# A change to a kernel

A Trainium2 kernel in raw Bass. Each change is traced through the code before it is run; then its result is given, and at the end why.

## The inputs

From the reference program:

~~~python
kernel_name = 'mk_prb_d1_jaxref_r8_a6d265'
~~~

The reference program's inputs, by name, type and shape:

~~~text
L0_attn_x: float32 [16, 256, 128]
L0_attn_Wq: float32 [128, 128]
L0_attn_bq: float32 [128]
L0_attn_Wl: float32 [128, 32]
L0_attn_bl: float32 [32]
L0_attn_Wk: float32 [32, 128]
L0_attn_bk: float32 [128]
L0_attn_Wv: float32 [32, 128]
L0_attn_bv: float32 [128]
L0_attn_Wo: float32 [128, 128]
L0_attn_bo: float32 [128]
L0_ffn_Wq: float32 [128, 256]
L0_ffn_bq: float32 [256]
L0_ffn_bn_gamma: float32 [32]
L0_ffn_bn_beta: float32 [32]
L0_ffn_sub_key0: float32 [32, 16]
L0_ffn_sub_key1: float32 [32, 16]
L0_ffn_expert_down: float32 [128, 128]
L0_ffn_expert_up: float32 [128, 128]
~~~

## The kernel

This version passes the check below. Parts that the changes do not touch are left out, as marked.

~~~python
from contextlib import ExitStack
import numpy as np
import concourse.bass as bass
from concourse import mybir
F32 = mybir.dt.float32
BF16 = mybir.dt.bfloat16
ALU = mybir.AluOpType
ACT = mybir.ActivationFunctionType
AX = mybir.AxisListType.X
P = 128
NEG = -1.0e20
C_ID, C_SEL, C_AVG, C_GRP = 0, 128, 164, 292
C_END = C_GRP + 248
def constants():
    c = np.zeros((P, C_END), np.float32)
    p = np.arange(P)
    c[p, C_ID + p] = 1.0
    for col in range(4):
        for r in range(9):
            c[32 * col + r, C_SEL + 18 * (col % 2) + 9 * (col // 2) + r] = 1.0
    c[:, C_AVG:C_AVG + P] = (p[:, None] % 32 == p[None, :] % 32) / 8.0
    c[p, C_GRP + 120 + p // 16] = 1.0
    return c
def program(nc, x, Wq, bq, Wl, bl, Wk, bk, Wv, bv, Wo, bo,
            fWq, fbq, gamma, beta, key0, key1, down, up, const, scratch, out):
    B, S, D = x.shape
    T = B * S
    NT = T // P
    CH = 512
    NC = T // CH
    TC = CH // P
    BT = S // P
    L = Wl.shape[1]
    H, DH = 16, 8
    NPAIR = H // 2
    SCALE = float(DH) ** -0.5
    VC = DH + 1
    FH, FQ = 8, 32
    G = 2 * FH
    NK = 32
    TOP = 4
    KP = NK + TOP
    E = down.shape[0]
    TERMS = 6
    ROWS = TERMS * DH
    PARTS = 3
    RUNS = (((0, 0, 3), (3, 0, 1), (4, 0, 2)),
            ((0, 0, 2), (2, 0, 3), (5, 0, 1)))
    RING = 4
    LAG = 11
    LN_EPS, BN_EPS, NORM_EPS = 1e-5, 1e-5, 1e-12
# ... lines 52 to 54 left out
    with ctx:
        def sb(name, shape, dt=F32):
            return ctx.enter_context(nc.sbuf_tensor(name, shape, dt))
        def sem(name):
            return ctx.enter_context(nc.semaphore(name))
# ... lines 60 to 68 left out
        fwq_sb = sb("fwq_sb", [P, 2 * P]); down_sb = sb("down_sb", [P, D]); up_sb = sb("up_sb", [P, D])
# ... lines 70 to 74 left out
        keys_n = sb("keys_n", [NK, 2, 3])
        keys_rep = sb("keys_rep", [NK, 4, 2, 16])
        kblk = sb("kblk", [P, 8, NK])
        x_sb = sb("x_sb", [P, NT, D])
        xnT = sb("xnT", [P, T])
        gT = xnT
        st6 = sb("st6", [P, NT, 6]); mv = sb("mv", [P, NT, 2])
        ve = sb("ve", [P, NT]); sd = sb("sd", [P, NT]); rs = sb('rs', [P, NT])
        nm = ve
# ... lines 84 to 87 left out
        fqT = sb("fqT", [P, 2, T])
        rn_t = sb("rn_t", [P, CH]); rn = sb("rn", [P, NT, G])
        QS = sb("QS", [P, RING, 2, NPAIR, S], BF16)
        KS = sb("KS", [P, RING, NPAIR, S], BF16)
# ... lines 92 to 95 left out
        xn_sb = Eb[:, 0, :].rearrange("p (a t d) -> p a t d", a=2, t=TC)
# ... lines 97 to 102 left out
        NH = BT * FH
        s_sb = sb("s_sb", [P, NH, 2, KP]); r_sb = sb("r_sb", [P, NH, KP])
        top8 = sb("top8", [P, NH, 2, 8]); top4 = sb("top4", [P, NH, 8])
        ZW = NK + 3 * TOP
# ... lines 107 to 109 left out
        ties = sb("ties", [P, NH, 6]); rank = sb("rank", [P, 4, NH, TOP])
        p0 = sb("p0", [P, NH, TOP]); p0s = sb("p0s", [P, NH, 2]); p0r = sb("p0r", [P, 3, NH])
        dd = sb("dd", [P, NH]); a0 = sb("a0", [P, NH, TOP])
        prod = sb("prod", [P, BT, FH, TOP, NK])
        wgT = sb("wgT", [P, S])
        bank = [ctx.enter_context(nc.psum_tensor(f"bank{i}", [P, 512], F32)) for i in range(4)]
        SJ = [ctx.enter_context(nc.psum_tensor(f"SJ{i}", [P, 1024], F32)) for i in range(2)]
        SI = [bank[0][:, :], bank[1][:, :]]
        psO, psM = bank[2][:, :], bank[3][:, :]
        psF = SI
        psX = [psO, SJ[1][:, 512:1024]]
        psQ, psK, psV, psW = SJ[0][:, 0:512], SJ[0][:, 512:1024], SJ[1][:, 0:512], psM
        psN = psO
        psG = [SJ[1][:, 0:512], SJ[1][:, 512:1024]]
        names = ("w0 w w2 stats aggr var std rstd nm xn xT xnT q q_ev k k_ev v v_ev f f_ev f_st "
                 "hi_q hi_k r_q r_k mid_q mid_k lo_q lo_k spill0 spill1 kn1 kn2 kn3 kn4 kn5 krep kmm kblk dT downT "
                 "bn ba bb bc bd g g_ev ff sq n2 n2s n2c rn n2r rnT bb1 wl wl_ev wkv wkv_ev vone kone qzero pad identb "
                 "si mx mh ms mt mt_ev mrow sj ex pv o_ev ct rd on onp onT y fin st0 st1 "
                 "fs fs_ev t8 t4 mr z ze es fd fe cmp c2 tie rk sel p0 ps p1 p2 dd fa rest pr wt wg xb").split()
        s = {n: sem("s_" + n) for n in names}
        s_x = [sem(f"s_x{c}") for c in range(NC)]
        s_load = [sem(f"s_load{i}") for i in range(RING)]
        block = ctx.enter_context(nc.Block())
        NSLOT = NPAIR * B + LAG + 6
        def col(v):
            return v.rearrange("(p a) -> p a", a=1)
        def four(v):
            return col(v).unsqueeze(0).to_broadcast([4, FQ, 1])
        W0LOADS = [(cst[:, :], const), (fwq_sb[:, :], fWq)]
        WLOADS = [(wl_sb[:, :], Wl), (wq_sb[:, :], Wq), (wkv_in[:, 0, :], Wk),
# ... lines 140 to 147 left out
        NSPILL = 2 * PARTS
        NLOAD = 2 * sum(len(runs) for runs in RUNS)
        @block.sync
        def _(sp):
            for c in range(NC):
                sp.dma_start(x_sb[:, TC * c:TC * (c + 1), :], xt[:, TC * c:TC * (c + 1), :]).then_inc(s_x[c], 16)
                if c == 1:
                    for dst, src in W0LOADS:
                        sp.dma_start(dst, src).then_inc(s["w0"], 16)
                    for dst, src in WLOADS:
                        sp.dma_start(dst, src).then_inc(s["w"], 16)
            for dst, src in W2LOADS:
                sp.dma_start(dst, src).then_inc(s["w2"], 16)
            def spill(c):
                for t in range(2):
                    sp.wait_ge(s["lo_q" if t == 0 else "lo_k"], c + 1)
                    for part in range(PARTS):
                        sp.dma_start(scratch[t, c, :, part],
                                     parts[:, c % 2, t, part, :]).then_inc(s[f"spill{c % 2}"], 16)
            def store(b):
                sp.wait_ge(s["fin"], b + 1)
                sp.dma_start(ot[:, BT * b:BT * (b + 1), :], ysb[:, b % 2, :, :]).then_inc(s[f"st{b % 2}"], 16)
            def load(b):
                c, o = b // 2, (b % 2) * S
                sp.wait_ge(s[f"spill{c % 2}"], 16 * NSPILL * (c // 2 + 1))
                if b >= RING:
                    sp.wait_ge(s["sj"], NPAIR * (b - RING + 1))
                for e in range(2):
                    for t, dst in ((0, QS[:, b % RING, e]), (1, KS[:, b % RING])):
                        for term, part, length in RUNS[t]:
                            r0 = 64 * e + DH * term
                            src = scratch[t, c, NPAIR * e:NPAIR * (e + 1), part:part + length].rearrange("r a d n -> (a d) r n")
                            sp.dma_start(dst[r0:r0 + DH * length], src[:, :, o:o + S]).then_inc(s_load[b % RING], 16)
            def max_rows(b):
                sp.wait_ge(s["mt_ev"], b + 1)
                for e in range(2):
                    for part in range(2):
                        src = (e * 2 + part) * NPAIR
                        r0 = 64 * e + ROWS + part
                        sp.dma_start(QS[r0:r0 + 1, b % RING, e, :, :], mT[src:src + NPAIR, :]).then_inc(s["mrow"], 16)
            sp.wait_ge(s["kone"], 1)
            sp.wait_ge(s["qzero"], 1)
            spill(0)
            load(0)
            load(1)
            for c in range(1, NC):
                spill(c)
            load(2)
            for it in range(1, B + 4):
                if it <= B:
                    max_rows(it - 1)
                if it + 2 < B:
                    load(it + 2)
                if it >= 4:
                    store(it - 4)
            for e in range(2):
                sp.wait_ge(s[f"st{e}"], 16 * B // 2)
        @block.scalar
        def _(act):
            A = nc.scalar.activation
            def qkv(c):
                act.wait_ge(s["v"], c + 1)
                act.wait_ge(s["vone"], 1)
                A(vhat[:, TC * c * H * VC:TC * (c + 1) * H * VC].rearrange("p (n v) -> p n v", v=VC)[:, :, 0:DH],
                  psV.rearrange("p (n v) -> p n v", v=DH), ACT.Copy).then_inc(s["v_ev"], 1)
                if c >= 2:
                    act.wait_ge(s[f"spill{c % 2}"], 16 * NSPILL * (c // 2))
                for t, nm in enumerate(("q", "k")):
                    act.wait_ge(s[nm + "_ev"], c + 1)
                    A(parts[:, c % 2, t, 0, :], q32[:, t, :], ACT.Copy).then_inc(s["hi_" + nm], 1)
                for t, nm in enumerate(("q", "k")):
                    act.wait_ge(s["r_" + nm], c + 1)
                    A(parts[:, c % 2, t, 1, :], r32[:, t, :], ACT.Copy).then_inc(s["mid_" + nm], 1)
            for c in range(NC + 3):
                if c < NC:
                    act.wait_ge(s["var"], c + 1)
                    A(sd[:, TC * c:TC * (c + 1)], ve[:, TC * c:TC * (c + 1)], ACT.Sqrt).then_inc(s["std"], 1)
                if 1 <= c <= NC:
                    act.wait_ge(s["xT"], c)
                    A(xnT[:, (c - 1) * CH:c * CH], psX[(c - 1) % 2], ACT.Copy).then_inc(s["xnT"], 1)
                if c < NC:
                    act.wait_ge(s["nm"], c + 1)
                    for n in range(TC * c, TC * (c + 1)):
                        last = A(xn_sb[:, c % 2, n % TC, :], x_sb[:, n, :], ACT.Identity,
                                 bias=nm[:, n:n + 1], scale=rs[:, n:n + 1])
                    last.then_inc(s["xn"], 1)
                if c == 3:
                    act.wait_ge(s["wl"], 1)
                    A(wlT[:, :], psW[0:L, 0:P], ACT.Copy).then_inc(s["wl_ev"], 1)
                if c == 4:
                    act.wait_ge(s["wkv"], 1)
                    act.wait_ge(s["w"], NW)
                    A(wkv[:, :, :], psW[:, 0:2 * D].rearrange("p (a d) -> p a d", a=2), ACT.Copy)
                    A(vecs[:, 8:9], psW[:, 2 * D:2 * D + 1], ACT.Identity, bias=vecs[:, 1:2])
                    A(vecs[:, 9:10], psW[:, 2 * D + 1:2 * D + 2], ACT.Identity, bias=vecs[:, 7:8]).then_inc(s["wkv_ev"], 1)
                if c == 6:
                    qkv(0)
                if 2 <= c <= NC + 1:
                    for r in range(2):
                        act.wait_ge(s["f"], 2 * (c - 2) + r + 1)
                        A(fqT[:, r, (c - 2) * CH:(c - 1) * CH], psF[r], ACT.Copy).then_inc(s["f_ev"], 1)
            act.wait_ge(s["kn2"], 1)
            A(keys_n[:, :, 1], keys_n[:, :, 0], ACT.Sqrt).then_inc(s["kn3"], 1)
            for slot in range(NSLOT):
                k = slot % 8
                if slot == 0:
                    qkv(1)
                    act.wait_ge(s["bc"], 1)
                    A(bnv[:, 6:7], bnv[:, 5:6], ACT.Sqrt).then_inc(s["bd"], 1)
                if slot < NC:
                    act.wait_ge(s["ff"], slot + 1)
                    if slot >= 1:
                        act.wait_ge(s["n2"], slot)
                    A(sq[:, :, :], fqT[:, :, slot * CH:(slot + 1) * CH], ACT.Square).then_inc(s["sq"], 1)
                if 1 <= slot < NC - 1:
                    qkv(slot + 1)
                if slot == NC:
                    act.wait_ge(s["n2"], NC)
                    A(rn_t[:, :], psN, ACT.Sqrt).then_inc(s["n2s"], 1)
                b = slot // 8 - 1
                if k == 1 and 0 <= b < B:
                    act.wait_ge(s["mt"], b + 1)
                    if b >= 1:
                        act.wait_ge(s["mrow"], 64 * b)
                    A(mT[:, :], psM[0:2 * H, 0:S], ACT.Copy).then_inc(s["mt_ev"], 1)
                if k in (2, 3) and 0 <= b < B:
                    t = k - 2
# ... lines 275 to 279 left out
                    A(s_sb[:, FH * t:FH * (t + 1), :, 0:NK].rearrange("p h a k -> p (h a) k"),
                      psM.rearrange("p (g k) -> p g k", k=NK), ACT.Copy).then_inc(s["fs_ev"], 1)
                m = slot - LAG - 4
                if m >= 0 and m % 2 == 0 and m // 2 < 4 * B:
                    g = m // 2
                    act.wait_ge(s["pv"], g + 1)
                    if g >= 4:
                        act.wait_ge(s["ct"], g // 4)
                    A(Osb[:, g % 4, :], psO[:, (g % 2) * S:(g % 2 + 1) * S], ACT.Copy).then_inc(s["o_ev"], 1)
                ba = (slot - LAG - 12) // 8
                if k == 7 and 0 <= ba < B:
                    act.wait_ge(s["onp"], ba + 1)
                    if ba >= 1:
                        act.wait_ge(s["y"], ba)
                    A(onT[:, :], psM[:, 0:S], ACT.Identity, bias=vecs[:, 9:10]).then_inc(s["onT"], 1)
                n = slot - LAG
                if 0 <= n < NPAIR * B:
# ... lines 297 to 299 left out
                    elif n == 0:
                        act.wait_ge(s["lo_q"], NC)
                        act.wait_ge(s["lo_k"], NC)
                    A(Eb[:, n % 4, :], SJ[n % 2][:, :], ACT.Exp).then_inc(s["ex"], 1)
                if slot in (NC, NC + 1):
                    for c in range(4 * (slot - NC), 4 * (slot - NC + 1)):
                        act.wait_ge(s["g"], c + 1)
                        A(gT[:, c * CH:(c + 1) * CH], psG[c % 2], ACT.Gelu).then_inc(s["g_ev"], 1)
                if k == 5 and 0 <= b < B:
                    act.wait_ge(s["z"], b + 1)
                    A(z_sb[:, :, :], z_sb[:, :, :], ACT.Exp).then_inc(s["ze"], 1)
        @block.tensor
        def _(pe):
            mm = nc.tensor.matmul
            def project(c):
                xc = xnT[:, c * CH:(c + 1) * CH]
                if c >= 1:
                    pe.wait_ge(s["q_ev"], c)
                mm(psQ, wq_sb[:, :], xc, start=True, stop=True).then_inc(s["q"], 1)
                if c >= 1:
                    pe.wait_ge(s["k_ev"], c)
                mm(psK, wkv[:, 0, :], xc, start=True, stop=True).then_inc(s["k"], 1)
                if c >= 1:
                    pe.wait_ge(s["v_ev"], c)
                for t in range(TC):
                    last = mm(psV[:, t * P:(t + 1) * P], xc[:, t * P:(t + 1) * P], wkv[:, 1, :], start=True, stop=True)
                last.then_inc(s["v"], 1)
            pe.wait_ge(s["w0"], NW0)
            for c in range(NC + 1):
                if c >= 1:
                    pe.wait_ge(s["xnT"], c)
                    for r in range(2):
                        if c >= 2:
                            pe.wait_ge(s["f_ev"], 2 * (c - 2) + r + 1)
                        mm(psF[r], fwq_sb[:, r * P:(r + 1) * P], xnT[:, (c - 1) * CH:c * CH],
                           start=True, stop=True).then_inc(s["f"], 1)
                if c < NC:
                    pe.wait_ge(s["xn"], c + 1)
                    if c >= 2:
                        pe.wait_ge(s["xnT"], c - 1)
                    for t in range(TC):
                        last = mm(psX[c % 2][:, t * P:(t + 1) * P], xn_sb[:, c % 2, t, :], ident, start=True, stop=True)
                    last.then_inc(s["xT"], 1)
                if c == 2:
                    pe.wait_ge(s["w"], NW)
                    mm(psW[0:L, 0:P], wl_sb[:, :], ident, start=True, stop=True).then_inc(s["wl"], 1)
                if c == 3:
                    pe.wait_ge(s["wl_ev"], 1)
                    mm(psW[:, 0:2 * D], wlT[:, :], wkv_in[:, :, :].rearrange("p a d -> p (a d)"), start=True, stop=True)
                    for a in range(2):
                        last = mm(psW[:, 2 * D + a:2 * D + a + 1], wkv_in[:, a, :], vecs[0:L, 6:7], start=True, stop=True)
                    last.then_inc(s["wkv"], 1)
                if c == 5:
                    pe.wait_ge(s["wkv_ev"], 1)
                    project(0)
            project(1)
            pe.wait_ge(s["xnT"], NC)
            pe.wait_ge(s["w2"], NW2)
            mm(psX[0][:, 0:E], down_sb[:, :], ident, start=True, stop=True).then_inc(s["dT"], 1)
            pe.wait_ge(s["krep"], 1)
            mm(psX[1][:, 0:NK], keys_rep[:, :, :, :].rearrange("k h a d -> k (h a d)"), cst[0:NK, 0:NK],
               start=True, stop=True).then_inc(s["kmm"], 1)
            pe.wait_ge(s["identb"], 1)
            def bn_means():
                pe.wait_ge(s["ba"], 1)
                pe.wait_ge(s["downT"], 1)
                for r in range(2):
                    last = mm(psX[0][:, 0:1], avg, bnv[:, r:r + 1], start=(r == 0), stop=(r == 1))
                last.then_inc(s["ba"], 1)
                pe.wait_ge(s["bb"], 1)
                for r in range(2):
                    last = mm(psX[0][:, 2:3], avg, bnv[:, 2 + r:3 + r], start=(r == 0), stop=(r == 1))
                last.then_inc(s["bb"], 1)
                pe.wait_ge(s["bc"], 1)
            def si(n):
                b, pr = n // NPAIR, n % NPAIR
                if pr == 0:
                    pe.wait_ge(s_load[b % RING], 16 * NLOAD * (b // RING + 1))
                for e in range(2):
                    if n >= 1:
                        pe.wait_ge(s["mx"], 2 * (n - 1) + e + 1)
                    else:
                        pe.wait_ge(s["f_ev"], 2 * NC)
                    r = slice(64 * e, 64 * e + ROWS)
                    for t in range(BT):
                        last = mm(SI[e][:, t * S:(t + 1) * S], QS[r, b % RING, e, pr, t * P:(t + 1) * P],
                                  KS[r, b % RING, pr, :], start=True, stop=True)
                    last.then_inc(s["si"], 1)
            def norms(c):
                pe.wait_ge(s["sq"], c + 1)
                for r in range(2):
                    at = C_GRP + 120 - (c * G + 8 * r)
                    last = mm(psN, cst[:, at:at + P], sq[:, r, :], start=(c + r == 0), stop=(c == NC - 1 and r == 1),
                              skip_group_check=True)
                last.then_inc(s["n2"], 1)
            for slot in range(NSLOT):
                k = slot % 8
                if 1 <= slot < NC - 1:
                    project(slot + 1)
                if slot < NPAIR * B:
                    si(slot)
                if slot == 0:
                    bn_means()
                if 1 <= slot <= NC:
                    norms(slot - 1)
                if slot == NC + 1:
                    pe.wait_ge(s["n2r"], 1)
                    for t in range(TC):
# ... lines 408 to 410 left out
                if 0 <= n < NPAIR * B:
# ... lines 412 to 416 left out
                    else:
                        pe.wait_ge(s["k_ev"], NC)
                        pe.wait_ge(s["g_ev"], NC)
                    for e in range(2):
# ... lines 421 to 426 left out
                if m >= 0 and m % 2 == 0 and m // 2 < 4 * B:
# ... lines 428 to 432 left out
                    else:
                        pe.wait_ge(s["rn"], 1)
                        pe.wait_ge(s["v_ev"], NC)
                    for t in range(BT):
                        for c in range(4):
# ... lines 438 to 464 left out
                if slot in (NC, NC + 1):
                    for c in range(4 * (slot - NC), 4 * (slot - NC + 1)):
                        if c >= 2:
                            pe.wait_ge(s["g_ev"], c - 1)
                        else:
                            pe.wait_ge(s["v_ev"], NC)
                            pe.wait_ge(s["kblk"], 1)
                        mm(psG[c % 2], downT[:, :], xnT[:, c * CH:(c + 1) * CH], start=True, stop=True).then_inc(s["g"], 1)
                b = (slot - LAG - 8) // 8
                if k == 3 and 0 <= b < B:
# ... lines 475 to 508 left out
        def _(dve):
            V = nc.vector
            step = [0]
            def chain(i):
                step[0] += 1
                i.then_inc(s["bb1"], 1)
                dve.wait_ge(s["bb1"], step[0])
            def q_ev(c):
                dve.wait_ge(s["q"], c + 1)
                if c == 0:
                    dve.wait_ge(s["w"], NW)
                if c >= 1:
                    dve.wait_ge(s["r_q"], c)
                    dve.wait_ge(s["hi_q"], c)
                V.tensor_scalar(q32[:, 0, :], psQ, vecs[:, 0:1], SCALE, ALU.add, ALU.mult).then_inc(s["q_ev"], 1)
            def k_ev(c):
                dve.wait_ge(s["k"], c + 1)
                if c >= 1:
                    dve.wait_ge(s["r_k"], c)
                    dve.wait_ge(s["hi_k"], c)
                V.tensor_scalar(q32[:, 1, :], psK, vecs[:, 8:9], None, ALU.add).then_inc(s["k_ev"], 1)
            def lo_k(c):
                dve.wait_ge(s["mid_k"], c + 1)
                V.tensor_tensor(parts[:, c % 2, 1, 2, :], r32[:, 1, :], parts[:, c % 2, 1, 1, :], ALU.subtract)\
                    .then_inc(s["lo_k"], 1)
            def unit_keys():
                dve.wait_ge(s["kn3"], 1)
                V.tensor_scalar(keys_n[:, :, 2], keys_n[:, :, 1], NORM_EPS, None, ALU.max).then_inc(s["kn4"], 1)
                dve.wait_ge(s["kn4"], 1)
                V.reciprocal(keys_n[:, :, 0], keys_n[:, :, 2]).then_inc(s["kn5"], 1)
                dve.wait_ge(s["kn5"], 1)
                for h in range(4):
                    last = V.tensor_tensor(keys_rep[:, h, :, :], keys[:, :, :],
                                           keys_n[:, :, 0:1].to_broadcast([NK, 2, 16]), ALU.mult)
                last.then_inc(s["krep"], 1)
            for c in range(NC + 3):
                if c < NC:
                    dve.wait_ge(s_x[c], 16)
                    tiles = range(TC * c, TC * (c + 1))
                    for n in tiles:
                        last = V.bn_stats(st6[:, n, :], x_sb[:, n, :])
                    last.then_inc(s["stats"], 1)
                    dve.wait_ge(s["stats"], c + 1)
                    for n in tiles:
                        last = V.bn_aggr(mv[:, n, :], st6[:, n, :])
                    last.then_inc(s["aggr"], 1)
                    dve.wait_ge(s["aggr"], c + 1)
                    V.tensor_scalar(ve[:, TC * c:TC * (c + 1)], mv[:, TC * c:TC * (c + 1), 1], LN_EPS, None, ALU.add)\
                        .then_inc(s["var"], 1)
                if c == 6:
                    q_ev(0)
                    k_ev(0)
                if c >= 3:
                    for r in range(2):
                        dve.wait_ge(s["f_ev"], 2 * (c - 3) + r + 1)
                        V.bn_stats(fst[:, r, c - 3, :], fqT[:, r, (c - 3) * CH:(c - 2) * CH]).then_inc(s["f_st"], 1)
                if c == NC - 1:
                    lo_k(0)
                if c < NC:
                    dve.wait_ge(s["std"], c + 1)
                    V.reciprocal(rs[:, TC * c:TC * (c + 1)], sd[:, TC * c:TC * (c + 1)]).then_inc(s["rstd"], 1)
                    dve.wait_ge(s["rstd"], c + 1)
                    V.scalar_tensor_tensor(nm[:, TC * c:TC * (c + 1)], mv[:, TC * c:TC * (c + 1), 0], -1.0,
                                           rs[:, TC * c:TC * (c + 1)], ALU.mult, ALU.mult).then_inc(s["nm"], 1)
                if c == 5:
                    dve.wait_ge(s["w0"], NW0)
                    V.tensor_copy(ident_b[:, :], ident).then_inc(s["identb"], 1)
                    dve.wait_ge(s["w2"], NW2)
                    V.tensor_tensor(keys_sq[:, :, :], keys[:, :, :], keys[:, :, :], ALU.mult).then_inc(s["kn1"], 1)
                    dve.wait_ge(s["kn1"], 1)
                    V.tensor_reduce(keys_n[:, :, 0], keys_sq[:, :, :], axis=AX, op=ALU.add).then_inc(s["kn2"], 1)
                if c == NC:
                    unit_keys()
            q_ev(1)
            dve.wait_ge(s["f_st"], 2 * NC)
            for r in range(2):
                last = V.bn_aggr(fmv[:, r, :], fst[:, r, :, :])
            chain(last)
            V.tensor_tensor(bnv[:, 0:2], fmv[:, :, 0], vecs[:, 4:6], ALU.add).then_inc(s["ba"], 1)
            dve.wait_ge(s["dT"], 1)
            V.tensor_copy(downT[:, :], psX[0][:, 0:E]).then_inc(s["downT"], 1)
            dve.wait_ge(s["kmm"], 1)
            V.tensor_tensor(kblk[:, :, :], psX[1][:, 0:NK].unsqueeze(1).to_broadcast([P, 8, NK]),
                            grp.unsqueeze(2).to_broadcast([P, 8, NK]), ALU.mult).then_inc(s["kblk"], 1)
            k_ev(1)
            def bn_solve():
                dve.wait_ge(s["ba"], 2)
                chain(V.tensor_copy(bnv[:, 4:5], psX[0][:, 0:1]))
                chain(V.tensor_scalar(bnv[:, 10:12], bnv[:, 0:2], bnv[:, 4:5], None, ALU.subtract))
                chain(V.tensor_tensor(bnv[:, 12:14], bnv[:, 10:12], bnv[:, 10:12], ALU.mult))
                V.tensor_tensor(bnv[:, 2:4], bnv[:, 12:14], fmv[:, :, 1], ALU.add).then_inc(s["bb"], 1)
                dve.wait_ge(s["bb"], 2)
                V.tensor_scalar(bnv[:, 5:6], psX[0][:, 2:3], BN_EPS, None, ALU.add).then_inc(s["bc"], 1)
                dve.wait_ge(s["bd"], 1)
                chain(V.reciprocal(bnv[:, 14:15], bnv[:, 6:7]))
                V.tensor_scalar(bnv[:, 10:12], vecs[:, 4:6], bnv[:, 4:5], None, ALU.subtract)
                chain(V.tensor_tensor(bnv[:, 7:8], bnv[:, 14:15], vecs[:, 2:3], ALU.mult))
                V.tensor_scalar(bnv[:, 8:10], bnv[:, 10:12], bnv[:, 7:8], vecs[:, 3:4], ALU.mult, ALU.add).then_inc(s["bn"], 1)
                dve.wait_ge(s["bn"], 1)
            for slot in range(NSLOT):
                k = slot % 8
                b = (slot - LAG - 9) // 8
                if k == 4 and 0 <= b < B:
                    dve.wait_ge(s["wt"], b + 1)
                    dve.wait_ge(s["g_ev"], NC)
                    if b >= 1:
                        dve.wait_ge(s["y"], b)
                    V.tensor_tensor(wgT[:, :], psM[:, 0:S], gT[:, b * S:(b + 1) * S], ALU.mult).then_inc(s["wg"], 1)
                b = (slot - LAG - 11) // 8
                if k == 6 and 0 <= b < B:
                    dve.wait_ge(s["ct"], b + 1)
                    ct = psM[:, 0:BT * H * VC].rearrange("p (h v) -> p h v", v=VC)
                    if b >= 1:
                        dve.wait_ge(s["onp"], b)
                    V.reciprocal(rden[:, :], ct[:, :, DH]).then_inc(s["rd"], 1)
                    dve.wait_ge(s["rd"], b + 1)
                    V.tensor_tensor(on[:, :, :].rearrange("p t (h v) -> p (t h) v", v=DH), ct[:, :, 0:DH],
                                    rden[:, :].unsqueeze(2).to_broadcast([P, BT * H, DH]), ALU.mult).then_inc(s["on"], 1)
                b = (slot - LAG - 13) // 8
                if k == 0 and 0 <= b < B:
# ... lines 629 to 632 left out
                    V.tensor_tensor(ysb[:, b % 2, :, :], psM[:, 0:S].rearrange("p (t d) -> p t d", t=BT),
                                    x_sb[:, BT * b:BT * (b + 1), :], ALU.add).then_inc(s["fin"], 1)
                b = slot // 8 - 1
                if k == 0 and 0 <= b < B:
# ... lines 637 to 641 left out
                    dve.wait_ge(s["mh"], b + 1)
                    V.tensor_tensor(mpart[:, :, :, 1, :], src, mpart[:, :, :, 0, :], ALU.subtract).then_inc(s["ms"], 1)
                if slot == 0:
                    bn_solve()
# ... lines 646 to 652 left out
                if slot < NPAIR * B:
                    bb, pr = slot // NPAIR, slot % NPAIR
                    for e in range(2):
                        dve.wait_ge(s["si"], 2 * slot + e + 1)
                        V.tensor_reduce(negm[:, bb % 2, e, :, pr], SI[e].rearrange("p (t j) -> p t j", j=S),
                                        axis=AX, op=ALU.max, negate=True).then_inc(s["mx"], 1)
                if 1 <= slot < NC - 1:
                    k_ev(slot + 1)
                if 1 <= slot < NC:
                    lo_k(slot)
                if slot == NC:
                    dve.wait_ge(s["n2s"], 1)
                    V.tensor_scalar(rn_t[:, :], rn_t[:, :], NORM_EPS, None, ALU.max).then_inc(s["n2c"], 1)
                    dve.wait_ge(s["n2c"], 1)
                    V.reciprocal(rn_t[:, :], rn_t[:, :]).then_inc(s["n2r"], 1)
                if slot == NC + 2:
                    dve.wait_ge(s["rnT"], 1)
                    V.tensor_copy(rn[:, :, :].rearrange("p (c t) g -> p t c g", t=TC),
                                  psN.rearrange("p (t c g) -> p t c g", t=TC, g=G)).then_inc(s["rn"], 1)
                if k in (2, 3) and 0 <= b < B:
                    t = k - 2
# ... lines 674 to 689 left out
                if k == 6 and 0 <= b < B:
# ... lines 691 to 695 left out
                    V.tensor_reduce(den[:, :, :], z_sb[:, :, NK + TOP:ZW].rearrange("p h (a k) -> p h a k", a=2),
                                    axis=AX, op=ALU.add).then_inc(s["fd"], 1)
                    V.scalar_tensor_tensor(r_sb[:, :, 0:NK], r_sb[:, :, 0:NK], NEG, z_sb[:, :, 0:NK],
                                           ALU.is_equal, ALU.mult).then_inc(s["es"], 1)
                    dve.wait_ge(s["fd"], b + 1)
                    V.reciprocal(dinv[:, :, :], den[:, :, :]).then_inc(s["fe"], 1)
        @block.gpsimd
        def _(pool):
            V = nc.gpsimd
            TT = V.tensor_tensor
# ... lines 706 to 709 left out
            V.memset(top4[:, :, TOP:8], NEG).then_inc(s["pad"], 1)
            def residues(c):
                for t, nm in enumerate(("q", "k")):
                    pool.wait_ge(s["hi_" + nm], c + 1)
                    if c >= 1:
                        pool.wait_ge(s["lo_" + nm], c)
                        pool.wait_ge(s["mid_" + nm], c)
                    TT(r32[:, t, :], q32[:, t, :], parts[:, c % 2, t, 0, :], ALU.subtract).then_inc(s["r_" + nm], 1)
                pool.wait_ge(s["mid_q"], c + 1)
                TT(parts[:, c % 2, 0, 2, :], r32[:, 0, :], parts[:, c % 2, 0, 1, :], ALU.subtract).then_inc(s["lo_q"], 1)
            residues(0)
            for slot in range(NSLOT):
# ... lines 722 to 725 left out
                if slot == NC:
                    pool.wait_ge(s["w2"], NW2)
                    pool.wait_ge(s["xn"], NC)
                    TT(x_sb[:, :, :], x_sb[:, :, :], bo_sb[:, :].unsqueeze(1).to_broadcast([P, NT, D]), ALU.add)\
                        .then_inc(s["xb"], 1)
# ... lines 731 to 737 left out
                if k == 4 and 0 <= b < B:
# ... lines 739 to 745 left out
                    rb = rn[:, BT * b:BT * (b + 1), :].rearrange("p t (h a) -> p (t h) a", a=2)
                    def per(a, n):
                        return rb[:, :, a:a + 1].to_broadcast([P, NH, n])
                    TT(z_sb[:, :, NK:NK + TOP], s_sb[:, :, 0, 0:TOP], per(0, TOP), ALU.mult)
                    TT(z_sb[:, :, NK + TOP:NK + 2 * TOP], top8[:, :, 0, 0:TOP], per(0, TOP), ALU.mult)
                    TT(z_sb[:, :, NK + 2 * TOP:ZW], top8[:, :, 1, 0:TOP], per(1, TOP), ALU.mult)
                    TT(z_sb[:, :, 0:NK], s_sb[:, :, 1, 0:NK], per(1, NK), ALU.mult).then_inc(s["z"], 1)
                    first = s_sb[:, :, 0, 0:TOP]
                    best = top8[:, :, 0, 0:TOP]
                    TT(cmp[:, :, :, :], best.unsqueeze(2).to_broadcast([P, NH, TOP, TOP]),
                       first.unsqueeze(3).to_broadcast([P, NH, TOP, TOP]), ALU.subtract).then_inc(s["cmp"], 1)
                    TT(ties[:, :, 0:3], first[:, :, 1:4], first[:, :, 0:3], ALU.subtract)
                    TT(ties[:, :, 3:5], first[:, :, 2:4], first[:, :, 0:2], ALU.subtract)
                    TT(ties[:, :, 5:6], first[:, :, 3:4], first[:, :, 0:1], ALU.subtract).then_inc(s["tie"], 1)
                    pool.wait_ge(s["cmp"], 2 * b + 1)
                    V.tensor_scalar(cmp[:, :, :, :], cmp[:, :, :, :], 0.0, None, ALU.is_gt).then_inc(s["cmp"], 1)
                    pool.wait_ge(s["tie"], 2 * b + 1)
                    V.tensor_scalar(ties[:, :, :], ties[:, :, :], 0.0, None, ALU.is_equal).then_inc(s["tie"], 1)
                    pool.wait_ge(s["cmp"], 2 * b + 2)
                    TT(cm2[:, :, :, :], cmp[:, :, :, 0:2], cmp[:, :, :, 2:4], ALU.add).then_inc(s["c2"], 1)
                    pool.wait_ge(s["c2"], b + 1)
                    TT(rank[:, 0, :, :], cm2[:, :, :, 0], cm2[:, :, :, 1], ALU.add).then_inc(s["rk"], 1)
                    pool.wait_ge(s["tie"], 2 * b + 2)
                    for i, (lo, n, at) in enumerate(((1, 3, 0), (2, 2, 3), (3, 1, 5))):
                        pool.wait_ge(s["rk"], 4 * b + i + 1)
                        TT(rank[:, 0, :, lo:TOP], rank[:, 0, :, lo:TOP], ties[:, :, at:at + n], ALU.add).then_inc(s["rk"], 1)
                    pool.wait_ge(s["rk"], 4 * b + 4)
                    V.tensor_scalar(rank[:, 1, :, :], rank[:, 0, :, :], float(TOP), None, ALU.is_lt).then_inc(s["sel"], 1)
# ... lines 774 to 808 left out
NAMES = ["L0_attn_x", "L0_attn_Wq", "L0_attn_bq", "L0_attn_Wl", "L0_attn_bl", "L0_attn_Wk", "L0_attn_bk",
         "L0_attn_Wv", "L0_attn_bv", "L0_attn_Wo", "L0_attn_bo", "L0_ffn_Wq", "L0_ffn_bq", "L0_ffn_bn_gamma",
         "L0_ffn_bn_beta", "L0_ffn_sub_key0", "L0_ffn_sub_key1", "L0_ffn_expert_down", "L0_ffn_expert_up"]
def kernel(**inputs):
# ... lines 813 to 816 left out
    for name in NAMES:
        a = np.ascontiguousarray(inputs[name])
        arrays[name] = a
        args.append(nc.dram_tensor(name, a.shape, mybir.dt.from_np(a.dtype), kind="ExternalInput").ap())
    arrays["const"] = constants()
    args.append(nc.dram_tensor("const", (P, C_END), F32, kind="ExternalInput").ap())
    shape = inputs["L0_attn_x"].shape
    args.append(nc.dram_tensor("qk_parts", (2, shape[0] // 2, 16, 3, 8, 512), BF16, kind="Internal").ap())
    args.append(nc.dram_tensor("out", shape, F32, kind="ExternalOutput").ap())
# ... lines 826 to 828 left out
~~~

## The check

Each version is built for the chip and then run in the instruction-level simulator with its race detector on. The run must end, and the outputs must be finite and agree with the reference within bounds. A version can fail by a data race, a semaphore race, a deadlock, NaN or inf, wrong values, a read of memory that it has not written, or a refusal by the build. The simulator fills memory that was never written with NaN and refuses most reads of bytes that still belong to an earlier tile. The race detector takes semaphore waits and drains, with what follows from them, as order. Queue order serves between TensorE's matmuls and transposes, except in the row-tile case below; on another engine it does not order a compute instruction's write after an earlier compute instruction's read, whatever the distance. It also counts as data races, when nothing orders them, two engines on one PSUM bank and 32-partition quadrant, reads included; two matmuls from different row tiles of one tiling mode into one bank and quadrant; and two Pool instructions in which different Q7 cores both read or both write the same 16 partitions, the cores being counted from each operand's start partition. A wait on an engine's compute instruction covers its earlier compute instructions. Most reads of SBUF or PSUM bytes last written under another tensor's name are refused, padding included.

## Change 1, to the kernel above

~~~diff
--- before.py
+++ after.py
@@ -116,12 +116,13 @@
         SJ = [ctx.enter_context(nc.psum_tensor(f"SJ{i}", [P, 1024], F32)) for i in range(2)]
         SI = [bank[0][:, :], bank[1][:, :]]
         psO, psM = bank[2][:, :], bank[3][:, :]
-        psF = SI
         psX = [psO, SJ[1][:, 512:1024]]
-        psQ, psK, psV, psW = SJ[0][:, 0:512], SJ[0][:, 512:1024], SJ[1][:, 0:512], psM
+        psQ, psK, psV = SJ[0][:, 0:512], SJ[0][:, 512:1024], SJ[1][:, 0:512]
+        psW = psQ
+        psF = [SI, [psM, psV]]
         psN = psO
         psG = [SJ[1][:, 0:512], SJ[1][:, 512:1024]]
-        names = ("w0 w w2 stats aggr var std rstd nm xn xT xnT q q_ev k k_ev v v_ev f f_ev f_st "
+        names = ("w0 w w2 stats aggr var std rstd nm xn xn2 xT xnT q q_ev k k_ev v v_ev f f_ev f_st "
                  "hi_q hi_k r_q r_k mid_q mid_k lo_q lo_k spill0 spill1 kn1 kn2 kn3 kn4 kn5 krep kmm kblk dT downT "
                  "bn ba bb bc bd g g_ev ff sq n2 n2s n2c rn n2r rnT bb1 wl wl_ev wkv wkv_ev vone kone qzero pad identb "
                  "si mx mh ms mt mt_ev mrow sj ex pv o_ev ct rd on onp onT y fin st0 st1 "
@@ -154,6 +155,7 @@
                 if c == 1:
                     for dst, src in W0LOADS:
                         sp.dma_start(dst, src).then_inc(s["w0"], 16)
+                if c == 3:
                     for dst, src in WLOADS:
                         sp.dma_start(dst, src).then_inc(s["w"], 16)
             for dst, src in W2LOADS:
@@ -205,11 +207,12 @@
         @block.scalar
         def _(act):
             A = nc.scalar.activation
-            def qkv(c):
+            def v_rows(c):
                 act.wait_ge(s["v"], c + 1)
                 act.wait_ge(s["vone"], 1)
                 A(vhat[:, TC * c * H * VC:TC * (c + 1) * H * VC].rearrange("p (n v) -> p n v", v=VC)[:, :, 0:DH],
                   psV.rearrange("p (n v) -> p n v", v=DH), ACT.Copy).then_inc(s["v_ev"], 1)
+            def split(c):
                 if c >= 2:
                     act.wait_ge(s[f"spill{c % 2}"], 16 * NSPILL * (c // 2))
                 for t, nm in enumerate(("q", "k")):
@@ -218,40 +221,44 @@
                 for t, nm in enumerate(("q", "k")):
                     act.wait_ge(s["r_" + nm], c + 1)
                     A(parts[:, c % 2, t, 1, :], r32[:, t, :], ACT.Copy).then_inc(s["mid_" + nm], 1)
-            for c in range(NC + 3):
-                if c < NC:
-                    act.wait_ge(s["var"], c + 1)
-                    A(sd[:, TC * c:TC * (c + 1)], ve[:, TC * c:TC * (c + 1)], ACT.Sqrt).then_inc(s["std"], 1)
+            for c in range(-1, NC + 2):
+                if 0 <= c < NC:
+                    act.wait_ge(s["nm"], c + 1)
+                    if c >= 2:
+                        act.wait_ge(s["xT"], c - 1)
+                    for t in range(TC // 2):
+                        n = TC * c + t
+                        last = A(xn_sb[:, c % 2, t, :], x_sb[:, n, :], ACT.Identity, bias=nm[:, n:n + 1], scale=rs[:, n:n + 1])
+                    last.then_inc(s["xn"], 1)
+                if c >= 2:
+                    for r in range(2):
+                        act.wait_ge(s["f"], 2 * (c - 2) + r + 1)
+                        A(fqT[:, r, (c - 2) * CH:(c - 1) * CH], psF[c % 2][r], ACT.Copy).then_inc(s["f_ev"], 1)
                 if 1 <= c <= NC:
                     act.wait_ge(s["xT"], c)
                     A(xnT[:, (c - 1) * CH:c * CH], psX[(c - 1) % 2], ACT.Copy).then_inc(s["xnT"], 1)
-                if c < NC:
-                    act.wait_ge(s["nm"], c + 1)
-                    for n in range(TC * c, TC * (c + 1)):
-                        last = A(xn_sb[:, c % 2, n % TC, :], x_sb[:, n, :], ACT.Identity,
-                                 bias=nm[:, n:n + 1], scale=rs[:, n:n + 1])
-                    last.then_inc(s["xn"], 1)
-                if c == 3:
+                if c + 1 < NC:
+                    act.wait_ge(s["var"], c + 2)
+                    A(sd[:, TC * (c + 1):TC * (c + 2)], ve[:, TC * (c + 1):TC * (c + 2)], ACT.Sqrt).then_inc(s["std"], 1)
+                if c == 4:
                     act.wait_ge(s["wl"], 1)
                     A(wlT[:, :], psW[0:L, 0:P], ACT.Copy).then_inc(s["wl_ev"], 1)
-                if c == 4:
+                if c == 5:
                     act.wait_ge(s["wkv"], 1)
                     act.wait_ge(s["w"], NW)
                     A(wkv[:, :, :], psW[:, 0:2 * D].rearrange("p (a d) -> p a d", a=2), ACT.Copy)
                     A(vecs[:, 8:9], psW[:, 2 * D:2 * D + 1], ACT.Identity, bias=vecs[:, 1:2])
                     A(vecs[:, 9:10], psW[:, 2 * D + 1:2 * D + 2], ACT.Identity, bias=vecs[:, 7:8]).then_inc(s["wkv_ev"], 1)
-                if c == 6:
-                    qkv(0)
-                if 2 <= c <= NC + 1:
-                    for r in range(2):
-                        act.wait_ge(s["f"], 2 * (c - 2) + r + 1)
-                        A(fqT[:, r, (c - 2) * CH:(c - 1) * CH], psF[r], ACT.Copy).then_inc(s["f_ev"], 1)
-            act.wait_ge(s["kn2"], 1)
-            A(keys_n[:, :, 1], keys_n[:, :, 0], ACT.Sqrt).then_inc(s["kn3"], 1)
+                if c == NC - 1:
+                    act.wait_ge(s["kn2"], 1)
+                    A(keys_n[:, :, 1], keys_n[:, :, 0], ACT.Sqrt).then_inc(s["kn3"], 1)
+                    split(0)
             for slot in range(NSLOT):
                 k = slot % 8
                 if slot == 0:
-                    qkv(1)
+                    v_rows(0)
+                    v_rows(1)
+                    split(1)
                     act.wait_ge(s["bc"], 1)
                     A(bnv[:, 6:7], bnv[:, 5:6], ACT.Sqrt).then_inc(s["bd"], 1)
                 if slot < NC:
@@ -260,7 +267,8 @@
                         act.wait_ge(s["n2"], slot)
                     A(sq[:, :, :], fqT[:, :, slot * CH:(slot + 1) * CH], ACT.Square).then_inc(s["sq"], 1)
                 if 1 <= slot < NC - 1:
-                    qkv(slot + 1)
+                    v_rows(slot + 1)
+                    split(slot + 1)
                 if slot == NC:
                     act.wait_ge(s["n2"], NC)
                     A(rn_t[:, :], psN, ACT.Sqrt).then_inc(s["n2s"], 1)
@@ -311,7 +319,7 @@
         @block.tensor
         def _(pe):
             mm = nc.tensor.matmul
-            def project(c):
+            def project_qk(c):
                 xc = xnT[:, c * CH:(c + 1) * CH]
                 if c >= 1:
                     pe.wait_ge(s["q_ev"], c)
@@ -319,40 +327,47 @@
                 if c >= 1:
                     pe.wait_ge(s["k_ev"], c)
                 mm(psK, wkv[:, 0, :], xc, start=True, stop=True).then_inc(s["k"], 1)
-                if c >= 1:
+            def project_v(c):
+                xc = xnT[:, c * CH:(c + 1) * CH]
+                if c == 0:
+                    pe.wait_ge(s["f_ev"], 2 * NC)
+                else:
                     pe.wait_ge(s["v_ev"], c)
                 for t in range(TC):
                     last = mm(psV[:, t * P:(t + 1) * P], xc[:, t * P:(t + 1) * P], wkv[:, 1, :], start=True, stop=True)
                 last.then_inc(s["v"], 1)
             pe.wait_ge(s["w0"], NW0)
             for c in range(NC + 1):
-                if c >= 1:
-                    pe.wait_ge(s["xnT"], c)
-                    for r in range(2):
-                        if c >= 2:
-                            pe.wait_ge(s["f_ev"], 2 * (c - 2) + r + 1)
-                        mm(psF[r], fwq_sb[:, r * P:(r + 1) * P], xnT[:, (c - 1) * CH:c * CH],
-                           start=True, stop=True).then_inc(s["f"], 1)
                 if c < NC:
                     pe.wait_ge(s["xn"], c + 1)
+                    pe.wait_ge(s["xn2"], c + 1)
                     if c >= 2:
                         pe.wait_ge(s["xnT"], c - 1)
                     for t in range(TC):
                         last = mm(psX[c % 2][:, t * P:(t + 1) * P], xn_sb[:, c % 2, t, :], ident, start=True, stop=True)
                     last.then_inc(s["xT"], 1)
-                if c == 2:
+                if c >= 1:
+                    pe.wait_ge(s["xnT"], c)
+                    for r in range(2):
+                        if c >= 3:
+                            pe.wait_ge(s["f_ev"], 2 * (c - 3) + r + 1)
+                        mm(psF[c % 2][r], fwq_sb[:, r * P:(r + 1) * P], xnT[:, (c - 1) * CH:c * CH],
+                           start=True, stop=True).then_inc(s["f"], 1)
+                if c == 3:
                     pe.wait_ge(s["w"], NW)
                     mm(psW[0:L, 0:P], wl_sb[:, :], ident, start=True, stop=True).then_inc(s["wl"], 1)
-                if c == 3:
+                if c == 4:
                     pe.wait_ge(s["wl_ev"], 1)
                     mm(psW[:, 0:2 * D], wlT[:, :], wkv_in[:, :, :].rearrange("p a d -> p (a d)"), start=True, stop=True)
                     for a in range(2):
                         last = mm(psW[:, 2 * D + a:2 * D + a + 1], wkv_in[:, a, :], vecs[0:L, 6:7], start=True, stop=True)
                     last.then_inc(s["wkv"], 1)
-                if c == 5:
+                if c == 6:
                     pe.wait_ge(s["wkv_ev"], 1)
-                    project(0)
-            project(1)
+                    project_qk(0)
+            project_qk(1)
+            project_v(0)
+            project_v(1)
             pe.wait_ge(s["xnT"], NC)
             pe.wait_ge(s["w2"], NW2)
             mm(psX[0][:, 0:E], down_sb[:, :], ident, start=True, stop=True).then_inc(s["dT"], 1)
@@ -395,7 +410,8 @@
             for slot in range(NSLOT):
                 k = slot % 8
                 if 1 <= slot < NC - 1:
-                    project(slot + 1)
+                    project_qk(slot + 1)
+                    project_v(slot + 1)
                 if slot < NPAIR * B:
                     si(slot)
                 if slot == 0:
@@ -541,35 +557,40 @@
                     last = V.tensor_tensor(keys_rep[:, h, :, :], keys[:, :, :],
                                            keys_n[:, :, 0:1].to_broadcast([NK, 2, 16]), ALU.mult)
                 last.then_inc(s["krep"], 1)
-            for c in range(NC + 3):
-                if c < NC:
-                    dve.wait_ge(s_x[c], 16)
-                    tiles = range(TC * c, TC * (c + 1))
+            for c in range(-1, NC + 3):
+                if 0 <= c < NC:
+                    dve.wait_ge(s["std"], c + 1)
+                    V.reciprocal(rs[:, TC * c:TC * (c + 1)], sd[:, TC * c:TC * (c + 1)]).then_inc(s["rstd"], 1)
+                    dve.wait_ge(s["rstd"], c + 1)
+                    V.scalar_tensor_tensor(nm[:, TC * c:TC * (c + 1)], mv[:, TC * c:TC * (c + 1), 0], -1.0,
+                                           rs[:, TC * c:TC * (c + 1)], ALU.mult, ALU.mult).then_inc(s["nm"], 1)
+                    if c >= 2:
+                        dve.wait_ge(s["xT"], c - 1)
+                    for t in range(TC // 2, TC):
+                        n = TC * c + t
+                        last = V.tensor_scalar(xn_sb[:, c % 2, t, :], x_sb[:, n, :], mv[:, n, 0:1], rs[:, n:n + 1],
+                                               ALU.subtract, ALU.mult)
+                    last.then_inc(s["xn2"], 1)
+                if c + 1 < NC:
+                    dve.wait_ge(s_x[c + 1], 16)
+                    tiles = range(TC * (c + 1), TC * (c + 2))
                     for n in tiles:
                         last = V.bn_stats(st6[:, n, :], x_sb[:, n, :])
                     last.then_inc(s["stats"], 1)
-                    dve.wait_ge(s["stats"], c + 1)
+                    dve.wait_ge(s["stats"], c + 2)
                     for n in tiles:
                         last = V.bn_aggr(mv[:, n, :], st6[:, n, :])
                     last.then_inc(s["aggr"], 1)
-                    dve.wait_ge(s["aggr"], c + 1)
-                    V.tensor_scalar(ve[:, TC * c:TC * (c + 1)], mv[:, TC * c:TC * (c + 1), 1], LN_EPS, None, ALU.add)\
-                        .then_inc(s["var"], 1)
-                if c == 6:
+                    dve.wait_ge(s["aggr"], c + 2)
+                    V.tensor_scalar(ve[:, TC * (c + 1):TC * (c + 2)], mv[:, TC * (c + 1):TC * (c + 2), 1],
+                                    LN_EPS, None, ALU.add).then_inc(s["var"], 1)
+                if c == NC - 1:
                     q_ev(0)
                     k_ev(0)
                 if c >= 3:
                     for r in range(2):
                         dve.wait_ge(s["f_ev"], 2 * (c - 3) + r + 1)
                         V.bn_stats(fst[:, r, c - 3, :], fqT[:, r, (c - 3) * CH:(c - 2) * CH]).then_inc(s["f_st"], 1)
-                if c == NC - 1:
-                    lo_k(0)
-                if c < NC:
-                    dve.wait_ge(s["std"], c + 1)
-                    V.reciprocal(rs[:, TC * c:TC * (c + 1)], sd[:, TC * c:TC * (c + 1)]).then_inc(s["rstd"], 1)
-                    dve.wait_ge(s["rstd"], c + 1)
-                    V.scalar_tensor_tensor(nm[:, TC * c:TC * (c + 1)], mv[:, TC * c:TC * (c + 1), 0], -1.0,
-                                           rs[:, TC * c:TC * (c + 1)], ALU.mult, ALU.mult).then_inc(s["nm"], 1)
                 if c == 5:
                     dve.wait_ge(s["w0"], NW0)
                     V.tensor_copy(ident_b[:, :], ident).then_inc(s["identb"], 1)
@@ -578,6 +599,7 @@
                     dve.wait_ge(s["kn1"], 1)
                     V.tensor_reduce(keys_n[:, :, 0], keys_sq[:, :, :], axis=AX, op=ALU.add).then_inc(s["kn2"], 1)
                 if c == NC:
+                    lo_k(0)
                     unit_keys()
             q_ev(1)
             dve.wait_ge(s["f_st"], 2 * NC)
~~~

### Trace

1. The hunks in diff order.
   - PSUM names: `psW` moves from bank3 to `psQ` (SJ0 low half). `psF` becomes `[SI, [psM, psV]]`, that is {bank0, bank1} and {bank3, SJ1 low half}. Semaphore `xn2` is added.
   - SP: WLOADS move from c == 1 to c == 3.
   - ACT: `qkv` splits into `v_rows` and `split`. The front loop runs from -1 to NC+1, reordered. It normalises half of each chunk and reads `psF[c % 2][r]`.
   - ACT slots: slot 0 does `v_rows(0)`, `v_rows(1)`, `split(1)`.
   - PE: `project` splits in two. The transpose now precedes the f matmuls, which write `psF[c % 2][r]`. The wl, wkv and project steps move one trip later.
   - DVE: the loop is shifted by one and writes the other half of `xn_sb` (`xn2`). `q_ev(0)`/`k_ev(0)` go to c = NC-1 and `lo_k(0)` to c = NC.

2. Sizes. The scratch has 512 columns per chunk and `load` uses `c, o = b // 2, (b % 2) * S`, so S = 256 and NC = B/2. The `g_ev` loop takes four chunks in each of slots NC and NC+1, which gives NC = 8 and TC = 4. The four banks plus two SJ tensors of two banks fill all eight banks. The new names are views of those tensors, so space does not grow.

3. SP loads. `wl` first waits `s["w"] >= NW` on PE at c = 3. SP issues WLOADS with no wait before them, so that wait is met. DVE `q_ev(0)` and ACT at c = 5 also wait for `w`. Closed.

4. Normalised halves. ACT writes tiles t = 0, 1 and DVE tiles t = 2, 3 of `xn_sb[:, c % 2]`. PE waits `xn >= c + 1` and `xn2 >= c + 1`. For reuse at c = 2, both writers wait `xT >= 1`, the transpose of chunk 0. At c = 7 they wait `xT >= 6`, the transpose of chunk 5, which has the same parity. DVE reads `mv` after its `aggr` wait and `rs` after its `rstd` wait. `nm` aliases `ve`, and DVE writes it only after `std`. Closed.

5. Does Pool's later write of `x_sb` race with the new DVE reads? Pool waits `xn >= NC`, which does not itself cover `xn2`. If residues(1) precedes that slot, it waits on `hi_q` 2, which follows ACT's wait for `v` 2, and PE's `v` follows `xn2` 8. The lines that call residues in the slot loop are left out, so that placement is not visible.

6. Is there a cycle at the start?
   - ACT c = -1 needs `var` 1, from DVE c = -1.
   - ACT c = 0 needs `nm` 1 and then `var` 2, both from DVE c = 0.
   - PE c = 0 gives `xT` 1. ACT c = 1 copies `xnT` chunk 0. PE c = 1 transposes chunk 1 and then issues f for chunk 0.
   - ACT c = 2 waits `f >= 1`, which PE c = 1 supplies.
   - In the middle, ACT c = 4 needs `wl` from PE c = 3, and ACT c = 5 needs `wkv` from PE c = 4. PE c = 6 needs `wkv_ev` from ACT c = 5.
   - At the end, `project_v(1)` waits `v_ev` 1, from ACT's slot 0, which comes before its wait for `v` 2.
   
   No cycle appears.

7. Which f buffer does each engine use? PE trip c does chunk c-1: `mm(psF[c % 2][r], ..., xnT[:, (c - 1) * CH:c * CH]`. Chunk j is therefore written in trip j+1, into `psF[(j + 1) % 2]`. ACT trip c does chunk c-2: `A(fqT[:, r, (c - 2) * CH:(c - 1) * CH], psF[c % 2][r], ...)`. Chunk j is therefore read in trip j+2, from `psF[j % 2]`. The two parities differ for every j.

8. First trip by hand. PE c = 1 writes chunk 0 into `psF[1]`, that is bank3 and SJ1 low half, raising `f` to 1 and 2. ACT c = 2 waits `f >= 1` and reads `psF[0][0]`, which is bank0. It then waits `f >= 2` and reads bank1.
   Could anything have written those banks? The only earlier PE outputs are `psX` (bank2 and SJ1 high half) and `psF[1]`. The first PE write to bank0 is f at c = 2, which waits `xnT >= 2`. ACT's `xnT` increment for chunk 1 comes after the two fqT copies in the same trip. Banks 0 and 1 are thus unwritten when read, on every schedule.

9. Is this also a race? The wait `xnT >= 2` on an ACT instruction covers ACT's earlier copies, so the PE write at c = 2 is ordered after the read. At ACT c = 3, `psF[1]` is read holding chunk 0, and PE c = 3 rewrites it only after `xnT >= 3`, again later in ACT's trip. At ACT c = 8, `psF[0]` holds chunk 5 where chunk 6 is wanted. At c = 9, `psF[1]` holds chunk 6 where chunk 7 is wanted. Each pair is ordered, so the mismatch gives stale data and not an unordered access.

10. What follows from the first read. The Copy moves bank0's unwritten contents into `fqT[:, 0, 0:512]`. The simulator fills such memory with NaN. DVE at c = 3 runs `bn_stats` on that chunk and `bn_aggr` then folds it into `fmv`, so the batch-norm statistics are NaN too. Later chunks hold finite values delayed by one chunk, which would be wrong values, but the NaN comes first. The Trainium skill on PSUM says a first kernel may read zeros there on silicon; the stated check uses the NaN fill instead.

11. Remaining places. `psW = psQ`: PE's `project_qk(0)` follows `wkv_ev`, so the two uses of SJ0's low half are ordered. `psV` serves f until `project_v(0)` waits `f_ev >= 16`. SI is reused at `si(0)` after the same count. `lo_k(0)` at DVE c = 8 needs `mid_k` 1, from ACT c = 7's `split(0)`; it precedes `q_ev(1)`, and no cycle forms. These close.

12. Weighing. The buffer parity in steps 7 and 8 is certain on every schedule and met early, at ACT trip 2. The printed waits order the accesses, so no race precedes it. The forecast is a failure by NaN arising from the copy of unwritten PSUM. The nearest alternative is that the check reports the same event as a read of never-written memory.

Verdict before the run: it produces NaN or inf (chance of passing: 3 in 100).

### Result

The version read memory that it had not written, or went out of bounds.

~~~text
RuntimeError: Attempt to read data for psum tensor bank0 (id: 1) accessed memory that's uninitialized
~~~

## Trying a fix

Steps 7 and 8 found it: bank0 is `psF[0][0]`, read by ACT at c = 2 for chunk 0, while PE put chunk 0 into `psF[1]`. The reader must use the writer's parity, so the ACT index becomes `(c - 1) % 2`. This is the only printed read of `psF`, and PE's reuse wait already fits.

~~~diff
--- before.py
+++ after.py
@@ -234,5 +234,5 @@
                     for r in range(2):
                         act.wait_ge(s["f"], 2 * (c - 2) + r + 1)
-                        A(fqT[:, r, (c - 2) * CH:(c - 1) * CH], psF[c % 2][r], ACT.Copy).then_inc(s["f_ev"], 1)
+                        A(fqT[:, r, (c - 2) * CH:(c - 1) * CH], psF[(c - 1) % 2][r], ACT.Copy).then_inc(s["f_ev"], 1)
                 if 1 <= c <= NC:
                     act.wait_ge(s["xT"], c)
~~~

Chunk j is now written and read in `psF[(j + 1) % 2]`. PE rewrites a pair at trip c only after `f_ev` counts chunk c - 3, its previous content. `project_v(0)` and `si(0)` wait for `f_ev` 16, which covers the last reads. No semaphore count or space changes. The remaining risk is a second fault behind the first, chiefly Pool's `x_sb` write against the DVE normalisation. Chance of passing: 88 in 100.

The patched version passed the check.

The pass confirms the parity diagnosis: each chunk is read from the pair it was written to. The patch cures the fault, adds no wait and gives up no part of the change; the patched version was not run on a chip. Indexing TensorE's matmul output with `(c - 1) % 2` instead would be another place to mend. On the Pool ordering that the forecast guessed at, the pass shows no race, in the simulator only.

## Why change 1 failed

The deciding rule comes from the code: producer and consumer must pick one buffer per chunk, and a count on `f` says only that a matmul finished. Before the change, a single `psF = SI` left no parity to differ.

A chip would be harmed by the failing version (not run): chunk 0 gets leftover PSUM contents, which the Trainium skill's PSUM page says persist, and chunks 1 to 7 get the result of the chunk before.

The trace in hindsight. The trace found the right cause, but the kind of failure it forecast was not the one reported. Steps 7 and 8 decided it, and they hold.

Step 10 is false in "The Copy moves bank0's unwritten contents" and in "the stated check uses the NaN fill instead": the check refused the read itself, so no NaN travelled on. Step 12 is false in "failure by NaN arising from the copy of unwritten PSUM": the result is a read of unwritten memory, which that step named only as the nearest alternative.

Step 5 left open where Pool calls `residues(1)`, since those lines are left out. The patched version keeps that code and passed, which settles the doubt for the simulator only. No second fault showed.

To carry over. When one PSUM buffer becomes two in a pipelined loop, work out for each chunk which buffer each side picks, however the indices are written: a producer one trip ahead of its consumer needs a different offset where both index by their own trip. A count on `f` shows that a matmul finished, not that it wrote the buffer being read.
